# A change to a kernel

A Trainium2 kernel in raw Bass. Each change is traced through the code before it is run; then its result is given, and at the end why.

## The inputs

From the reference program:

~~~python
kernel_name = 'mk_prb_d4_jaxref_r8_1f27cb'
~~~

The reference program's inputs, by name, type and shape:

~~~text
L0_attn_hidden_states: float32 [8, 256, 128]
L0_attn_Wq: float32 [128, 128]
L0_attn_Wk: float32 [128, 128]
L0_attn_Wv: float32 [128, 128]
L0_attn_Wlr: float32 [32, 128]
L0_attn_Wg: float32 [128, 128]
L0_attn_Wo: float32 [128, 128]
L0_attn_cq: float32 [128, 4]
L0_attn_ck: float32 [128, 4]
L0_attn_cv: float32 [128, 4]
L0_attn_W_in_init: float32 [1, 4, 16, 8]
L0_attn_W_out_init: float32 [1, 4, 16, 8]
L0_attn_ln_g: float32 [8]
L0_attn_ln_b: float32 [8]
L0_ffn_ternary_weight: int32 [128, 128]
L0_ffn_bias: float32 [128]
L0_ffn_act_scale: float32 []
L1_attn_W_DQ: float32 [64, 8]
L1_attn_W_UQ: float32 [8, 64]
L1_attn_W_DKV: float32 [128, 8]
L1_attn_W_UKV: float32 [16, 128]
L1_attn_W_QR: float32 [64, 8]
L1_attn_W_KR: float32 [64, 8]
L1_attn_W_O: float32 [8, 8]
L1_attn_q_norm_w: float32 [8]
L1_attn_k_norm_w: float32 [8]
L1_ffn_gate_w: float32 [8, 128]
L1_ffn_expert_w1: float32 [8, 128, 256]
L1_ffn_expert_w2: float32 [8, 256, 128]
L1_ffn_ln_gamma: float32 [128]
L1_ffn_ln_beta: float32 [128]
L2_attn_wq: float32 [128, 128]
L2_attn_wk: float32 [128, 128]
L2_attn_wv: float32 [128, 128]
L2_attn_wo: float32 [128, 128]
L2_attn_bo: float32 [128]
L2_ffn_Wg: float32 [16, 128]
L2_ffn_bg: float32 [16]
L2_ffn_Wgu: float32 [16, 128, 256]
L2_ffn_bgu: float32 [16, 256]
L2_ffn_Wd: float32 [16, 128, 128]
L2_ffn_bd: float32 [16, 128]
L3_attn_g1: float32 [128]
L3_attn_b1: float32 [128]
L3_attn_Wa: float32 [128, 128]
L3_attn_ba: float32 [128]
L3_attn_Wb: float32 [128, 128]
L3_attn_bb: float32 [128]
L3_attn_Wc: float32 [128, 128]
L3_attn_bc: float32 [128]
L3_attn_g2: float32 [128]
L3_attn_b2: float32 [128]
L3_attn_W1: float32 [128, 512]
L3_attn_bm1: float32 [512]
L3_attn_W2: float32 [512, 128]
L3_attn_bm2: float32 [128]
L3_ffn_w_gate: float32 [352, 128]
L3_ffn_w_up: float32 [352, 128]
L3_ffn_w_down: float32 [128, 352]
~~~

## The kernel

This version passes the check below. Parts that the changes do not touch are left out, as marked.

~~~python
import math
from contextlib import ExitStack
import concourse.bass as bass
from concourse import mybir
ALU = mybir.AluOpType
ACT = mybir.ActivationFunctionType
AX = mybir.AxisListType
F32 = mybir.dt.float32
BF16 = mybir.dt.bfloat16
F32R = mybir.dt.float32r
I32 = mybir.dt.int32
B, L, D = 8, 256, 128
H = 16
HD = D // H
P = 128
NT = B * L // P
TPB = L // P
N = B * L
CH = 512
NC = N // CH
TPC = CH // P
LN_EPS = 1e-5
def rep(ap, axis, n):
    shape = list(ap.shape)
    return ap.unsqueeze(axis).to_broadcast(shape[:axis] + [n] + shape[axis:])
# ... lines 26 to 31 left out
class Order:
    def __init__(self, engine, semaphore):
        self.engine, self.semaphore, self.base, self.turn, self.count = engine, semaphore, 0, 0, 0
    def mark(self, instruction):
        self.count += 1
        return instruction.then_inc(self.semaphore, 1)
    def settle(self):
        self.engine.wait_ge(self.semaphore, self.turn + (self.base + self.count))
    def then(self, instruction):
        self.mark(instruction)
        self.settle()
    def enter(self, i, per_turn):
        self.base, self.count, self.turn, self.per_turn = self.base + self.count, 0, i * per_turn, per_turn
    def leave(self, turns):
        assert self.count == self.per_turn, (self.count, self.per_turn)
        self.base, self.count, self.turn = self.base + turns * self.per_turn, 0, 0
# ... lines 48 to 51 left out
        self.xn = self.keep("xn", [P, NT, D])
        self.xnT = self.keep("xnT", [D, N])
        self.eye = self.keep("eye", [P, P])
# ... lines 55 to 58 left out
    def sem(self, name):
        self.sems.append(self.nc.alloc_semaphore(name=name))
        return self.sems[-1]
# ... lines 62 to 65 left out
class Loads:
    def __init__(self, core, local, stage, items):
        self.tensors = {name: local.enter_context(core.nc.sbuf_tensor(f"{stage}_{name}", shape, F32)) for name, shape, _ in items}
        self.items, self.loaded = items, core.sem(f"{stage}_loads")
    def issue(self, sp):
        for name, shape, view in self.items:
            out = self.tensors[name]
            sp.dma_start(out[:, :, :] if len(shape) == 3 else out[:, :], view).then_inc(self.loaded, 16)
    def wait(self, engine):
        engine.wait_ge(self.loaded, 16 * len(self.items))
    def __getitem__(self, name):
        return self.tensors[name]
def load_x(core, x_dram, fast):
    nc, loaded = core.nc, core.sem("x_loaded")
    pool_done = core.sem("x_pool_done")
    with nc.Block() as block:
# ... lines 82 to 90 left out
        def _(pool):
# ... lines 92 to 95 left out
            for eye in (core.eye, core.eye16):
                order.mark(nc.gpsimd.affine_select(
                    out=eye[:, :], in_=eye[:, :], compare_op=ALU.not_equal, fill=1.0,
                    base=0, pattern=[[-1, P]], channel_multiplier=1))
            order.settle()
            order.then(nc.gpsimd.memset(core.head_of[:, :], 1.0))
            for sign, base in ((1, 0), (-1, HD - 1)):
# ... lines 103 to 114 stand in the diff
        eps_col = sb("eps_col", [P, 1])
        turned = [local.enter_context(nc.psum_tensor(f"{name}_turned{i}", [P, CH], F32)) for i in range(2)]
        dve_order = core.sem(f"{name}_dve_order")
# ... lines 118 to 121 left out
        turned_taken = core.sem(f"{name}_turned_taken")
        with nc.Block() as block:
# ... lines 124 to 128 left out
            def _(pool):
                for z in zero:
                    z.zero()
            @block.vector
# ... lines 133 to 141 stand in the diff
                dve.wait_ge(std_ready, 1)
                order.then(nc.vector.reciprocal(rstd[:, :], std[:, :]))
                for t in range(NT):
                    nc.vector.tensor_scalar(dst[:, t, :], src[:, t, :], mean_var[:, t, 0:1], rstd[:, t:t + 1],
                                            ALU.subtract, ALU.mult).then_inc(normed, 1)
# ... lines 147 to 180 left out
class Fast:
    def __init__(self, core, local, weights_dram, taps_dram, w_in_dram, w_out_dram, g_dram, b_dram):
        def sb(n, shape, dtype=F32):
            return local.enter_context(core.nc.sbuf_tensor(f"l0_{n}", shape, dtype))
        self.core, self.weights_dram = core, weights_dram
        self.taps_dram, self.first_drams, self.affine_drams = taps_dram, (w_in_dram, w_out_dram), (g_dram, b_dram)
        self.zeroed, self.weights_in, self.consts_in = core.sem("l0_zeroed"), core.sem("l0_weights_in"), core.sem("l0_consts_in")
        self.firsts_in, self.cleared = core.sem("l0_firsts_in"), core.sem("l0_cleared")
        self.weights = sb("weights", [D, SLOTS, 48])
# ... lines 190 to 192 left out
        self.rows = [sb(f"rows{j}", [P, NCK, B, 2, CK]) for j in range(3)]
# ... lines 194 to 208 left out
    def issue(self, sp):
        for h in range(H):
            own = slice(h * HD, (h + 1) * HD)
            sp.dma_start(self.taps[own, :, :], self.taps_dram[h].rearrange("(j d) t -> d j t", d=HD)).then_inc(self.consts_in, 16)
        for h in range(H):
            own = slice(h * HD, (h + 1) * HD)
            for j, dram in enumerate(self.first_drams):
                sp.dma_start(self.first[own, j, :], dram[h].rearrange("i d -> d i"), allow_slow_non_contiguous=True).then_inc(self.firsts_in, 16)
        for dst, src in zip((self.ln_g, self.ln_b), self.affine_drams):
            sp.dma_start(dst[:, :], src).then_inc(self.firsts_in, 16)
# ... lines 219 to 227 left out
        order.then(pool.affine_select(out=self.norm_back[:, :, :], in_=self.norm_back[:, :, :], compare_op=ALU.not_equal, fill=1.0,
                                      base=0, pattern=[[-H, B], [-1, H], [0, HD]], channel_multiplier=1))
# ... lines 230 to 238 left out
        order.then(pool.affine_select(out=self.token_sel[:, :, :, :], in_=self.token_sel[:, :, :, :], compare_op=ALU.not_equal,
                                      fill=1.0, base=0, pattern=[[-64, 2], [-1, HH], [-HH, 8]], channel_multiplier=1))
        for half in (4, 2, 1):
# ... lines 242 to 246 left out
        order.then(pool.affine_select(out=self.later[:, :], in_=self.later[:, :], compare_op=ALU.is_gt, fill=0.0,
                                      base=0, pattern=[[-1, P]], channel_multiplier=1))
# ... lines 249 to 252 left out
        for j, weights in enumerate((self.w_in, self.w_out)):
# ... lines 254 to 257 left out
        for half in range(2):
# ... lines 259 to 266 left out
def l0_project(core, fast):
# ... lines 268 to 270 left out
    with ExitStack() as local:
        def sb(n, shape):
            return local.enter_context(nc.sbuf_tensor(f"l0p_{n}", shape, F32))
# ... lines 274 to 293 left out
        with nc.Block() as block:
# ... lines 295 to 310 left out
            def _(pe):
                def project(j):
                    weights = fast.project[:, j, :, :].rearrange("p h d -> p (h d)")
# ... lines 314 to 486 left out
        def sb(n, shape):
            return local.enter_context(nc.sbuf_tensor(f"l0s_{n}", shape, F32))
        def ps(n, shape=(P, CH)):
            return local.enter_context(nc.psum_tensor(f"l0s_{n}_ps", list(shape), F32))
        def pair(n, shape):
            return [sb(f"{n}{i}", shape) for i in range(2)]
# ... lines 493 to 505 left out
        turned = pair("turned", [P, 2, P])
        scale, inv, bias = sb("scale", [P, 1]), sb("inv", [P, 1]), sb("bias", [P, D])
        level, spare, mean, square = sb("level", [P, P]), sb("spare", [P, P]), sb("mean", [P, H]), sb("square", [P, H, HD])
# ... lines 509 to 517 left out
        def sem(n):
            return core.sem(f"l0s_{n}")
        drawn = sem("drawn")
        scored, down, exped, ready = ({n: sem(f"{n}_{x}") for n in SETS} for x in ("scored", "down", "exped", "ready"))
# ... lines 522 to 791 left out
        def sb(n, shape, dtype=F32):
            return local.enter_context(nc.sbuf_tensor(f"l0f_{n}", shape, dtype))
        def ps(n, shape):
            return local.enter_context(nc.psum_tensor(f"l0f_{n}", shape, F32))
# ... lines 796 to 799 left out
        gated = sb("gated", [D, N])
        heads = ps("heads", [D, BANKS, PER_BANK, 2, 4, CK])
        gate_ps = [ps(f"gate{i}", [D, CH]) for i in range(2)]
        result = [ps(f"result{i}", [P, TPC, D]) for i in range(2)]
# ... lines 804 to 920 left out
        def sb(n, shape, dtype=F32):
            return local.enter_context(core.nc.sbuf_tensor(f"{stage}r_{n}", shape, dtype))
        self.core, self.experts, self.choices = core, experts, choices
# ... lines 924 to 926 left out
        self.xn = self.sent[0][:, :, 0:D]
        self.rows = sb("rows", [P, self.tiles, columns])
        self.ranks, self.carry = sb("ranks", [P, experts]), sb("carry", [P, experts, NT])
        self.before, self.all = sb("before", [P, P]), sb("all", [P, P])
# ... lines 931 to 933 left out
        self.best, self.spare = sb("best", [P, NT]), sb("spare", [P, NT, experts])
# ... lines 935 to 946 left out
        self.loaded = [core.sem(f"{stage}r_loaded{c}") for c in range(NC)]
    def zero(self):
        pool = self.core.nc.gpsimd
        pool.memset(self.rows[:, :, :], 0.0).then_inc(self.blank, 1)
        pool.wait_ge(self.blank, 1)
        pool.iota(self.rows[:, :, D:D + 1].bitcast(I32), [[P, self.tiles], [1, 1]], base=N * self.choices,
                  channel_multiplier=1).then_inc(self.blank, 1)
        for i in range(self.choices):
            pool.iota(self.sent[i][:, :, D:D + 1].bitcast(I32), [[P, NT], [1, 1]], base=i * N, channel_multiplier=1)
        for e in range(self.experts):
            pool.memset(self.ranks[:, e:e + 1], float(self.experts - e))
        for j in range(self.tiles):
            pool.memset(self.tile_at[:, j:j + 1], float(j * P))
        pool.memset(self.one[:, :], 1.0)
        pool.memset(self.all[:, :], 1.0)
        pool.memset(self.before[:, :], 1.0)
        pool.memset(self.carry[:, :, :], 1.0).then_inc(self.drawn, 1)
        pool.wait_ge(self.drawn, 1)
        pool.memset(self.carry[:, :, 0:1], 0.0)
        pool.affine_select(out=self.before[:, :], in_=self.before[:, :], compare_op=ALU.is_gt, fill=0.0, base=0,
                           pattern=[[1, P]], channel_multiplier=-1).then_inc(self.drawn, 1)
    def issue(self, sp):
        sp.wait_ge(self.blank, 2)
        sp.dma_start(self.rows_dram.rearrange("(t p) d -> p t d", p=P), self.rows[:, :, :]).then_inc(self.blanked, 16)
# ... lines 971 to 1034 left out
        rows = self.rows_dram.rearrange("(t p) d -> p t d", p=P)
# ... lines 1036 to 1053 left out
        def sb(n, shape, dtype=F32):
            return local.enter_context(core.nc.sbuf_tensor(f"l1_{n}", shape, dtype))
# ... lines 1056 to 1073 left out
        def sb(n, shape, dtype=F32):
            return local.enter_context(nc.sbuf_tensor(f"l1p_{n}", shape, dtype))
        def ps(n, shape):
            return local.enter_context(nc.psum_tensor(f"l1p_{n}", shape, F32))
        left, right = ([loads[n] for n in names] for names in (("dq", "dkv", "kr"), ("uq", "ukv", "qr")))
        maps = sb("maps", [D, 4, HD])
        wide = sb("wide", [D, 4 * D + E1])
        gain = loads["gain"]
# ... lines 1082 to 1090 left out
        turned = [ps(f"turned{i}", [P, CH]) for i in range(2)]
# ... lines 1092 to 1100 left out
        turned_made, turned_taken = core.sem("l1p_turned_made"), core.sem("l1p_turned_taken")
# ... lines 1102 to 1261 left out
        def sb(n, shape, dtype=F32):
            return local.enter_context(nc.sbuf_tensor(f"l1a_{n}", shape, dtype))
        def ps(n, shape):
            return local.enter_context(nc.psum_tensor(f"l1a_{n}", shape, F32))
# ... lines 1266 to 1269 left out
        weights = [sb(f"weights{i}", [P, CH]) for i in range(2)]
# ... lines 1271 to 1274 left out
        part = sb("part", [P, TPB, D])
# ... lines 1276 to 1292 left out
        earlier, totals = (out_ps[:, :, :].rearrange("p t d -> p (t d)")[:, i * NT * E1:(i + 1) * NT * E1] for i in range(2))
# ... lines 1294 to 1456 left out
                def finish(b):
                    dve.wait_ge(out_made, (b + 1) * 2)
                    order.then(nc.vector.reciprocal(rsum[:, :, :], out_ps[:, :, D:D + H]))
                    for tile in range(TPB):
                        order.mark(nc.vector.tensor_tensor(part[:, tile, :].rearrange("p (h o) -> p h o", o=HD),
                                                           out_ps[:, tile, 0:D].rearrange("p (h o) -> p h o", o=HD),
                                                           rep(rsum[:, tile, :], 2, HD), ALU.mult))
                    order.settle()
                    rows = core.x[:, bass.ds(b * TPB, TPB), :]
                    order.then(nc.vector.tensor_tensor(rows, rows, part[:, :, :], ALU.add))
# ... lines 1467 to 1497 left out
        def sb(n, shape):
            return local.enter_context(core.nc.sbuf_tensor(f"l1e_{n}", shape, F32))
# ... lines 1500 to 1514 left out
    def wait(self, pe, j):
        if j == 0:
            pe.wait_ge(self.w_in, 32 * self.HELD)
        elif j >= self.HELD:
            pe.wait_ge(self.later_in[j - self.HELD], 32)
def l1_experts(core, lat, route, experts):
# ... lines 1521 to 1523 left out
    with ExitStack() as local:
        def sb(n, shape, dtype=F32):
            return local.enter_context(nc.sbuf_tensor(f"l1e_{n}", shape, dtype))
        def ps(n, shape):
            return local.enter_context(nc.psum_tensor(f"l1e_{n}", shape, F32))
# ... lines 1529 to 1532 left out
        prob, share, scale = sb("prob", [P, NT]), sb("share", [P, NT]), sb("scale", [P, NT])
        done, mixed = sb("done", [P, T, D]), sb("mixed", [P, NT, D])
        stats, mean_var = sb("stats", [P, NT, 6]), sb("mean_var", [P, NT, 2])
        rstd, minus, eps_col = sb("rstd", [P, NT]), sb("minus", [P, NT]), sb("eps_col", [P, 1])
        turned, up, down = ([ps(f"{n}{i}", [P, CH]) for i in range(2)] for n in ("turned", "up", "down"))
# ... lines 1538 to 1540 left out
        turned_made, turned_taken = core.sem("l1e_turned_made"), core.sem("l1e_turned_taken")
        upped, bent = core.sem("l1e_upped"), core.sem("l1e_bent")
        downed, down_taken = core.sem("l1e_downed"), core.sem("l1e_down_taken")
# ... lines 1544 to 1548 left out
        with nc.Block() as block:
# ... lines 1550 to 1602 left out
            def _(act):
# ... lines 1604 to 1615 left out
                for t in range(BY_ACT):
                    nc.scalar.activation(mixed[:, t, :], mixed[:, t, :], ACT.Identity, bias=minus[:, t:t + 1],
                                         scale=rstd[:, t:t + 1]).then_inc(act_normed, 1)
# ... lines 1619 to 1672 left out
ALPHA, CLAMP = 1.702, 7.0
KV = D + H
class Linear:
    def __init__(self, core, local):
        def sb(n, shape, dtype=F32):
            return local.enter_context(core.nc.sbuf_tensor(f"l2_{n}", shape, dtype))
# ... lines 1679 to 1682 left out
class Gated:
    HELD = 20
    def __init__(self, core, local, tiles, wgu_dram, wd_dram):
        def sb(n, shape, dtype=F32):
            return local.enter_context(core.nc.sbuf_tensor(f"l2e_{n}", shape, dtype))
        self.drams = wgu_dram, wd_dram
        self.wgu, self.wd = sb("wgu", [D, self.HELD, 2 * F2]), sb("wd", [F2, self.HELD, D])
        self.index, self.half = sb("index", [P, 1], I32), sb("half", [P, 2])
# ... lines 1691 to 1700 left out
    def wait(self, pe, j):
        if j == 0:
            pe.wait_ge(self.w_in, 32 * self.HELD)
        elif j >= self.HELD:
            pe.wait_ge(self.later_in[j - self.HELD], 32)
def l2_loads(core, local, wq, wkvr, wo, bo, bg, bgu, bd):
    return Loads(core, local, "l2a", [
        ("wq", [D, D], wq), ("wkvr", [D, KVR], wkvr), ("wo", [D, D], wo), ("bo", [P, D], bo.partition_broadcast(P)),
        ("bg", [P, E2], bg.partition_broadcast(P)), ("bgu", [F2, E2, 2], bgu), ("bd", [E2, D], bd)])
def l2_attention(core, lin, loads, route, gated, four):
# ... lines 1711 to 1717 stand in the diff
        wq, wkvr, wo, bo, bg, bgu, bd = (loads[n] for n in ("wq", "wkvr", "wo", "bo", "bg", "bgu", "bd"))
        k = sb("k", [P, NT, D])
        v = sb("v", [P, NT, D + 1])
        low, low_k = ([sb(f"{n}{i}", [P, CH]) for i in range(2)] for n in ("low", "low_k"))
# ... lines 1722 to 1730 left out
        with ExitStack() as first_half, nc.Block() as block:
# ... lines 1732 to 1736 left out
            def _(sp):
                sp.wait_ge(route.tiled, 1)
                for j in range(Gated.HELD // 2):
                    gated.load(sp, route, j)
            @block.gpsimd
            def _(pool):
                nc.gpsimd.iota(gated.index[:, :], [[1, 1]], base=0, channel_multiplier=1).then_inc(indexed, 1)
# ... lines 1744 to 1749 stand in the diff
            @block.tensor
            def _(pe):
                loads.wait(pe)
# ... lines 1753 to 1763 left out
                def sums(b):
# ... lines 1765 to 1866 left out
        with ExitStack() as second_half, nc.Block() as block:
            def ps(n, shape):
                return second_half.enter_context(nc.psum_tensor(f"l2b_{n}", shape, F32))
            attended = [ps(f"attended{i}", [P, TPB, KV]) for i in range(2)]
            turned = [ps(f"turned{i}", [D, L]) for i in range(2)]
            result = [ps(f"result{i}", [P, TPB, D]) for i in range(2)]
# ... lines 1873 to 1878 left out
            order_sem = core.sem("l2b_dve_order")
            attended_made, mean_ready, turned_made, turned_taken, result_made, added = (
# ... lines 1881 to 1938 left out
            def _(act):
                def keep_shares(c):
                    act.wait_ge(share_turned, c + 1)
                    nc.scalar.copy(shareT[:, c * CH:(c + 1) * CH], side[c % 2][0:E2, :]).then_inc(share_kept, 1)
# ... lines 1943 to 1945 left out
                for b in range(B):
                    act.wait_ge(turned_made, b + 1)
                    nc.scalar.copy(meanT[b % 2][:, :], turned[b % 2][:, :]).then_inc(turned_taken, 1)
                    if 1 <= b < NC:
# ... lines 1950 to 1956 stand in the diff
                    nc.vector.tensor_tensor(rows, rows, result[b % 2][:, :, :], ALU.add).then_inc(added, 1)
                for b in range(B):
# ... lines 1959 to 1968 left out
                    if b == 0:
                        dve.wait_ge(bias_chosen, 1)
                        chosen = side[1][:, F2:F2 + 2 * T].rearrange("p (j t) -> p j t", j=2)
                        nc.vector.tensor_scalar_mul(gated.bias[:, 0, :], chosen[:, 0, :], ALPHA).then_inc(bias_ready, 1)
# ... lines 1973 to 1983 stand in the diff
    with ExitStack() as local:
        def sb(n, shape, dtype=F32):
            return local.enter_context(nc.sbuf_tensor(f"l2e_{n}", shape, dtype))
        def ps(n, shape):
            return local.enter_context(nc.psum_tensor(f"l2e_{n}", shape, F32))
        rowsT = [sb(f"rowsT{i}", [D, P]) for i in range(3)]
        bent, lift, hidden = ([sb(f"{n}{i}", [F2, P]) for i in range(2)] for n in ("bent", "lift", "hidden"))
        done = sb("done", [P, T, D])
        mixed = [sb(f"mixed{i}", [P, NT, D]) for i in range(2)]
        turned, gate_ps, up_ps, down = ([ps(f"{n}{i}", [P, CH]) for i in range(2)] for n in ("turned", "gate_ps", "up_ps", "down"))
        dve_order = core.sem("l2e_dve_order")
        turned_made, turned_taken = core.sem("l2e_turned_made"), core.sem("l2e_turned_taken")
        gate_made, up_made, bent_in, lifted, made_hidden = (core.sem(f"l2e_{n}") for n in ("gate_made", "up_made", "bent_in", "lifted", "made_hidden"))
        downed, down_taken = core.sem("l2e_downed"), core.sem("l2e_down_taken")
        with nc.Block() as block:
            @block.sync
            def _(sp):
# ... lines 2001 to 2006 stand in the diff
                for j in range(T):
                    pool.wait_ge(down_taken, j + 1)
                    route.return_rows(done, j)
# ... lines 2010 to 2043 left out
            def _(act):
                for j in range(T):
# ... lines 2046 to 2048 left out
                    nc.scalar.activation(bent[j % 2][:, :], gate_ps[j % 2][:, 0:P], ACT.Silu, bias=gated.bias[:, 0, j:j + 1],
                                         scale=ALPHA).then_inc(bent_in, 1)
# ... lines 2051 to 2054 left out
            def _(dve):
# ... lines 2056 to 2061 left out
                def take_down(j):
                    route.wait_rows(dve, j)
                    dve.wait_ge(downed, j + 1)
                    nc.vector.tensor_scalar(done[:, j, :], down[j % 2][:, 0:P], route.rows[:, j, D + 1:D + 2], None,
                                            ALU.mult).then_inc(down_taken, 1)
# ... lines 2067 to 2069 left out
                for j in range(T):
# ... lines 2071 to 2074 left out
                    if j >= 2:
                        dve.wait_ge(downed, j - 1)
                    nc.vector.scalar_tensor_tensor(hidden[j % 2][:, :], bent[j % 2][:, :], TOP, lift[j % 2][:, :],
                                                   ALU.min, ALU.mult).then_inc(made_hidden, 1)
# ... lines 2079 to 2089 stand in the diff
BLK = 16
KT3 = 3
WIDTHS = [P, P, W3 - 2 * P]
XB, HB = D // BLK, W3 // BLK
# ... lines 2094 to 2099 left out
EXPONENT = 0x7F800000
BELOW_ONE = 1.0 - 2.0 ** -24
GRAIN = 0.75 * 2.0 ** 23
def fp4_scales(nc, order, source, scale, inv):
    order.then(nc.vector.tensor_reduce(scale, source, AX.X, ALU.max, apply_absolute_value=True))
    order.then(nc.vector.tensor_scalar(scale, scale, 1.0 / 6.0, 1e-12, ALU.mult, ALU.max))
    order.then(nc.vector.reciprocal(inv, scale))
    order.then(nc.vector.tensor_scalar_mul(inv, inv, BELOW_ONE))
def fp4_levels(nc, order, source, inv, level, grain, last=True):
    order.then(nc.vector.tensor_tensor(level, source, inv, ALU.mult))
    order.then(nc.vector.tensor_scalar(grain.bitcast(I32), level.bitcast(I32), EXPONENT, None, ALU.bitwise_and))
    order.then(nc.vector.tensor_scalar(grain, grain, 1.0, GRAIN, ALU.max, ALU.mult))
    order.then(nc.vector.tensor_tensor(level, level, grain, ALU.add))
    if last:
        order.then(nc.vector.tensor_tensor(level, level, grain, ALU.subtract))
class Four:
    def __init__(self, core, local, w_gate_dram, w_up_dram, w_down_dram):
        def sb(n, shape, dtype=F32):
            return local.enter_context(core.nc.sbuf_tensor(f"l3q_{n}", shape, dtype))
        self.core, self.drams = core, (w_gate_dram, w_up_dram, w_down_dram)
        self.weights = sb("weights", [P, WB, BLK])
        self.wlevel, self.wgrain = sb("wlevel", [P, WB, BLK]), sb("wgrain", [P, WB, BLK])
# ... lines 2122 to 2128 stand in the diff
            return local.enter_context(core.nc.sbuf_tensor(f"l3q_{n}", shape, dtype))
        self.gate_upT, self.downT = sb("gate_upT", [D, 2 * W3]), sb("downT", [P, KT3, D])
        self.xlevel, self.xgrain = sb("xlevel", [P, NT * XB, BLK]), sb("xgrain", [P, NT * XB, BLK])
        self.xscale, self.xinv = sb("xscale", [P, NT * XB]), sb("xinv", [P, NT * XB])
        self.silu, self.up = ([sb(f"{n}{b}", [P, TPB, W3]) for b in range(B)] for n in ("silu", "up"))
        self.turned, self.taken = core.sem("l3q_turned"), core.sem("l3q_taken")
    def issue(self, sp):
        sp.wait_ge(self.zeroed, 1)
        for part, src in zip(self.rows, self.drams):
            for k, width in enumerate(WIDTHS):
                sp.dma_start(part[0:width, k * XB:(k + 1) * XB, :].rearrange("p b e -> p (b e)"),
                             src[k * P:k * P + width, :]).then_inc(self.loaded, 16)
# ... lines 2141 to 2163 stand in the diff
            for k, width in enumerate(WIDTHS):
                last = nc.tensor.transpose(bank[:, k * P:k * P + width], part[0:width, k * XB:(k + 1) * XB, :].rearrange("p b e -> p (b e)"),
                                           eye[0:width, 0:width])
            last.then_inc(self.turned, 1)
        flat = self.down_rows.rearrange("p b e -> p (b e)")
        for k, width in enumerate(WIDTHS):
            last = nc.tensor.transpose(banks[2][0:width, k * P:(k + 1) * P], flat[:, k * P:k * P + width], eye[:, :])
        last.then_inc(self.turned, 1)
    def take(self, act, banks):
        nc = self.core.nc
        for i in range(2):
            act.wait_ge(self.turned, i + 1)
            nc.scalar.copy(self.gate_upT[:, i * W3:(i + 1) * W3], banks[i][:, 0:W3]).then_inc(self.taken, 1)
        act.wait_ge(self.turned, 3)
        nc.scalar.copy(self.downT[:, 0:2, :].rearrange("p k d -> p (k d)"), banks[2][:, 0:2 * P]).then_inc(self.taken, 1)
        nc.scalar.copy(self.downT[0:WIDTHS[2], 2, :], banks[2][0:WIDTHS[2], 2 * P:3 * P]).then_inc(self.taken, 1)
def l3_norms(core, inner, hT, loads, norms, four):
    nc = core.nc
# ... lines 2182 to 2192 stand in the diff
        with nc.Block() as block:
            @block.sync
            def _(sp):
                for load in loads:
                    load.issue(sp)
            @block.vector
            def _(dve):
# ... lines 2200 to 2217 stand in the diff
                for t in range(NT):
                    nc.vector.tensor_scalar(inner[:, t, :], core.x[:, t, :], mean_var[:, t, 0:1], both[:, t:t + 1],
                                            ALU.subtract, ALU.mult).then_inc(normed, 1)
            @block.scalar
            def _(act):
                four.take(act, banks)
                act.wait_ge(var_ready, 1)
                nc.scalar.activation(std[:, :], mean_var[:, :, 1], ACT.Sqrt, bias=eps_col[:, :]).then_inc(std_ready, 1)
                act.wait_ge(left_ready, 1)
                nc.scalar.activation(left[:, :], left[:, :], ACT.Sqrt, bias=eps_col[:, :]).then_inc(left_rooted, 1)
                loads[0].wait(act)
                for c in range(NC):
                    act.wait_ge(turned_ready, c + 1)
                    nc.scalar.activation(hT[:, c * CH:(c + 1) * CH], turned[c % 2][:, :], ACT.Identity, bias=norms[:, 1:2],
                                         scale=norms[:, 0:1]).then_inc(turned_taken, 1)
# ... lines 2233 to 2238 stand in the diff
                    for j in range(TPC):
                        t = c * TPC + j
                        pe.wait_ge(normed, t + 1)
                        last = nc.tensor.transpose(turned[c % 2][:, j * P:(j + 1) * P], inner[:, t, :], core.eye[:, :])
                    last.then_inc(turned_ready, 1)
def l3_recurrence(core, hT, y, loads, four):
    nc = core.nc
    HALF = NT * XB // 2
    with ExitStack() as local:
        def sb(n, shape, dtype=F32):
            return local.enter_context(nc.sbuf_tensor(f"l3r_{n}", shape, dtype))
# ... lines 2250 to 2253 left out
        gate_ps, up_ps = (local.enter_context(nc.psum_tensor(f"l3r_{n}", [P, TPB, CH], F32)) for n in ("gate", "up"))
        pre = [bank[:, i, :] for bank in (gate_ps, up_ps) for i in range(2)]
        x_turn = local.enter_context(nc.psum_tensor("l3r_x_turn", [D, L], F32))
        turned = [local.enter_context(nc.psum_tensor(f"l3r_turned{i}", [P, TPC, D], F32)) for i in range(2)]
        made, bent = core.sem("l3r_made"), core.sem("l3r_bent")
        dve_order, scanned = core.sem("l3r_dve_order"), core.sem("l3r_scanned")
        turned_made, turned_taken = core.sem("l3r_turned_made"), core.sem("l3r_turned_taken")
        x_leveled, x_ready, x_turned, x_taken, gated, kept = (
            core.sem(f"l3r_{n}") for n in ("x_leveled", "x_ready", "x_turned", "x_taken", "gated", "kept"))
        STEPS = 3 * NC
        with nc.Block() as block:
# ... lines 2265 to 2316 left out
            def _(act):
# ... lines 2318 to 2326 left out
                for b in range(B):
                    if b + 1 < B:
                        if b >= 1:
                            act.wait_ge(gated, 2 * b)
                        take_input(b + 1)
                    for t in range(TPB):
                        act.wait_ge(gated, 2 * b + t + 1)
                        nc.scalar.activation(four.silu[b][:, t, :], gate_ps[:, t, 0:W3], ACT.Silu)
                        nc.scalar.copy(four.up[b][:, t, :], up_ps[:, t, 0:W3]).then_inc(kept, 1)
            @block.vector
            def _(dve):
# ... lines 2338 to 2343 stand in the diff
                    fp4_levels(nc, order, source, rep(four.xinv[:, part], 2, BLK), level, grain, last=False)
                    nc.vector.tensor_tensor(level, level, grain, ALU.subtract).then_inc(x_leveled, 1)
                for c in range(NC):
                    cols = slice(c * CH, (c + 1) * CH)
                    dve.wait_ge(bent, 3 * (c + 1))
                    a, b, gate = abc[:, 0, cols], abc[:, 1, cols], abc[:, 2, cols]
                    order.then(nc.vector.scalar_tensor_tensor(b, a, 1.0, b, ALU.subtract, ALU.mult))
                    for s in range(CH // L):
                        part = slice(c * CH + s * L, c * CH + (s + 1) * L)
                        order.mark(nc.vector.tensor_tensor_scan(state[:, part], abc[:, 0, part], abc[:, 1, part], 0.0,
                                                                ALU.mult, ALU.subtract))
# ... lines 2355 to 2363 stand in the diff
        def sb(n, shape, dtype=F32):
            return local.enter_context(nc.sbuf_tensor(f"l3t_{n}", shape, dtype))
        def pair(n, shape):
            return [sb(f"{n}{i}", shape) for i in range(2)]
        def ps(n, shape):
            return local.enter_context(nc.psum_tensor(f"l3t_{n}", shape, F32))
        w1, w2, bias1, bias2 = (loads[n] for n in ("w1", "w2", "bias1", "bias2"))
# ... lines 2371 to 2383 stand in the diff
            @block.sync
            def _(sp):
                view = out_dram.rearrange("b (s p) d -> p (b s) d", p=P)
                for b in range(B):
                    rows = slice(b * TPB, (b + 1) * TPB)
                    sp.wait_ge(whole, b + 1)
                    sp.dma_start(view[:, rows, :], core.x[:, rows, :]).then_inc(stored, 16)
# ... lines 2391 to 2400 stand in the diff
                        pool.wait_ge(h_turned, b - 1)
                    nc.gpsimd.tensor_tensor(h4[b % 2][:, :, :].rearrange("p t (k e) -> p (t k) e", e=BLK), level[b % 2][:, :, :],
                                            rep(scale[b % 2][:, :], 2, BLK), ALU.mult).then_inc(h_ready, 1)
            @block.tensor
            def _(pe):
                loads.wait(pe)
# ... lines 2407 to 2413 left out
                def descend(c):
# ... lines 2415 to 2421 left out
                    last.then_inc(downed, 1)
                def turn_hidden(b):
                    pe.wait_ge(h_ready, b + 1)
                    if b:
                        pe.wait_ge(h_taken, 2 * b)
                    for t in range(TPB):
                        for k, width in enumerate(WIDTHS):
# ... lines 2429 to 2441 stand in the diff
                    if c + 1 < NC:
                        climb(c + 1)
# ... lines 2444 to 2450 left out
            def _(act):
# ... lines 2452 to 2468 left out
                for b in range(NC, B):
                    take_hidden(b)
# ... lines 2471 to 2480 stand in the diff
                def finish(b):
# ... lines 2482 to 2499 stand in the diff
    return [nc.dram_tensor(f"{stage}_{n}", shape, F32, kind="Internal").ap()
            for n, shape in (("rows", (tiles * P, columns)), ("done", (choices * N + tiles * P, D)))]
def build(nc, io, out_dram):
    with ExitStack() as stack:
        core = Core(nc, stack)
# ... lines 2505 to 2512 left out
        with ExitStack() as local:
# ... lines 2514 to 2516 left out
            loads = l1_loads(core, local, io["l1_dq"], io["l1_uq"], io["l1_dkv"], io["l1_ukv"], io["l1_kr"], io["l1_qr"],
# ... lines 2518 to 2523 left out
        with ExitStack() as last:
            four = Four(core, last, io["l3_w_gate"], io["l3_w_up"], io["l3_w_down"])
            with ExitStack() as local:
                lin = Linear(core, local)
                tiles = 2 * NT + E2 - 1
# ... lines 2529 to 2537 stand in the diff
            four.enter(last)
            norms = loads[0]["norms"]
            inner, y = (last.enter_context(nc.sbuf_tensor(f"l3_{n}", [P, NT, D], F32)) for n in ("inner", "y"))
# ... lines 2541 to 2547 stand in the diff
    g = {k: np.asarray(v) for k, v in inputs.items()}
    out = {"x": g["L0_attn_hidden_states"]}
# ... lines 2550 to 2598 left out
~~~

## The check

Each version is built for the chip and then run in the instruction-level simulator with its race detector on. The run must end, and the outputs must be finite and agree with the reference within bounds. A version can fail by a data race, a semaphore race, a deadlock, NaN or inf, wrong values, a read of memory that it has not written, or a refusal by the build. The simulator fills memory that was never written with NaN and refuses most reads of bytes that still belong to an earlier tile.

## Change 1, to the kernel above

~~~diff
--- before.py
+++ after.py
@@ -103,12 +103,12 @@
                 order.then(nc.gpsimd.affine_select(
                     out=core.head_of[:, :], in_=core.head_of[:, :], compare_op=ALU.is_ge, fill=0.0,
                     base=base, pattern=[[-sign * HD, H]], channel_multiplier=sign))
-def layer_norm(core, name, src, dst, dstT, eps, gain=None, shift=None, ready=None, loads=(), zero=()):
+def layer_norm(core, name, src, dst, dstT, eps, gain=None, shift=None, ready=None, loads=(), zero=(), made_stats=None):
     nc = core.nc
     with ExitStack() as local:
         def sb(n, shape, dtype=F32):
             return local.enter_context(nc.sbuf_tensor(f"{name}_{n}", shape, dtype))
-        stats = sb("stats", [P, NT, 6])
+        stats = made_stats if made_stats is not None else sb("stats", [P, NT, 6])
         mean_var = sb("mean_var", [P, NT, 2])
         std = sb("std", [P, NT])
         rstd = sb("rstd", [P, NT])
@@ -133,9 +133,10 @@
             def _(dve):
                 order = Order(dve, dve_order)
                 order.mark(nc.vector.memset(eps_col[:, :], eps))
-                for t in range(NT):
-                    order.mark(nc.vector.bn_stats(stats[:, t, :], src[:, t, :]))
-                order.settle()
+                if made_stats is None:
+                    for t in range(NT):
+                        order.mark(nc.vector.bn_stats(stats[:, t, :], src[:, t, :]))
+                    order.settle()
                 for t in range(NT):
                     last = nc.vector.bn_aggr(mean_var[:, t, :], stats[:, t, :])
                     order.mark(last) if t < NT - 1 else last.then_inc(var_ready, 1)
@@ -1711,7 +1712,7 @@
     nc = core.nc
     EPS = 1e-6
     T = route.tiles
-    EARLY = 9
+    EARLY = 7
     with ExitStack() as local:
         def sb(n, shape, dtype=F32):
             return local.enter_context(nc.sbuf_tensor(f"l2a_{n}", shape, dtype))
@@ -1744,6 +1745,7 @@
                 nc.gpsimd.memset(v[:, :, D:D + 1], 1.0).then_inc(ones_in, 1)
                 loads.wait(pool)
                 nc.gpsimd.tensor_tensor(core.x[:, :, :], core.x[:, :, :], rep(bo[:, :], 1, NT), ALU.add).then_inc(biased, 1)
+                four.zero()
                 pool.wait_ge(shared, 2)
                 route.spread_rows(0, range(NT))
                 route.spread_rows(1, range(EARLY))
@@ -1950,7 +1952,7 @@
                         keep_shares(b)
             @block.vector
             def _(dve):
-                order, weights_order = Order(dve, order_sem), Order(dve, four.w_order)
+                order = Order(dve, order_sem)
                 def finish(b):
                     dve.wait_ge(result_made, b + 1)
                     rows = core.x[:, b * TPB:(b + 1) * TPB, :]
@@ -1973,11 +1975,9 @@
                         nc.vector.tensor_scalar_add(gated.bias[:, 1, :], chosen[:, 1, :], 1.0).then_inc(bias_ready, 1)
                     if b >= 2:
                         finish(b - 2)
-                    if b < 6:
-                        four.round_part(dve, weights_order, b)
                 finish(B - 2)
                 finish(B - 1)
-def l2_experts(core, route, gated):
+def l2_experts(core, route, gated, four):
     nc = core.nc
     TOP = ALPHA * CLAMP / (1.0 + math.exp(-ALPHA * CLAMP))
     T, HELD = route.tiles, Gated.HELD
@@ -2001,6 +2001,8 @@
                 for j in range(T - HELD):
                     sp.wait_ge(downed, j + 1)
                     gated.load(sp, route, j + HELD)
+                    if j == 4:
+                        four.issue(sp)
                 route.load_results(sp, mixed)
             @block.gpsimd
             def _(pool):
@@ -2079,11 +2081,14 @@
                     if j >= 1:
                         take_down(j - 1)
                 take_down(T - 1)
+                four.round_weights(dve, order)
                 for c in range(NC):
                     dve.wait_ge(route.loaded[c], 32)
                     rows = slice(c * TPC, (c + 1) * TPC)
                     for results in mixed:
                         order.then(nc.vector.tensor_tensor(core.x[:, rows, :], core.x[:, rows, :], results[:, rows, :], ALU.add))
+                    for t in range(c * TPC, (c + 1) * TPC):
+                        order.mark(nc.vector.bn_stats(four.x_stats[:, t, :], core.x[:, t, :]))
 F3 = 4 * D
 FK = F3 // P
 W3 = 352
@@ -2122,7 +2127,9 @@
         self.wscale, self.winv = sb("wscale", [P, WB]), sb("winv", [P, WB])
         self.rows = [self.weights[:, i * KT3 * XB:(i + 1) * KT3 * XB, :] for i in range(2)]
         self.down_rows = self.weights[:, 2 * KT3 * XB:, :]
-        self.loaded, self.zeroed, self.w_order = (core.sem(f"l3q_{n}") for n in ("loaded", "zeroed", "w_order"))
+        self.x_stats, self.y_stats = sb("x_stats", [P, NT, 6]), sb("y_stats", [P, NT, 6])
+        self.mean_var, self.rstd = sb("mean_var", [P, NT, 2]), sb("rstd", [P, NT])
+        self.loaded, self.zeroed = core.sem("l3q_loaded"), core.sem("l3q_zeroed")
     def enter(self, local):
         core = self.core
         def sb(n, shape, dtype=F32):
@@ -2141,23 +2148,15 @@
         sp.dma_start(self.down_rows.rearrange("p b e -> p (b e)"), self.drams[2]).then_inc(self.loaded, 16)
     def zero(self):
         self.core.nc.gpsimd.memset(self.weights[:, :, :], 0.0).then_inc(self.zeroed, 1)
-    def round_part(self, dve, order, part):
+    def round_weights(self, dve, order):
         nc, weights, level, grain = self.core.nc, self.weights[:, :, :], self.wlevel[:, :, :], self.wgrain[:, :, :]
         scale, inv = self.wscale[:, :], self.winv[:, :]
-        if part == 0:
-            dve.wait_ge(self.loaded, 16 * 7)
-            fp4_scales(nc, order, weights, scale, inv)
-        elif part == 1:
-            order.then(nc.vector.tensor_tensor(level, weights, rep(inv, 2, BLK), ALU.mult))
-        elif part == 2:
-            order.then(nc.vector.tensor_scalar(grain.bitcast(I32), level.bitcast(I32), EXPONENT, None, ALU.bitwise_and))
-            order.then(nc.vector.tensor_scalar(grain, grain, 1.0, GRAIN, ALU.max, ALU.mult))
-        elif part == 3:
-            order.then(nc.vector.tensor_tensor(level, level, grain, ALU.add))
-        elif part == 4:
-            order.then(nc.vector.tensor_tensor(level, level, grain, ALU.subtract))
-        else:
-            order.then(nc.vector.tensor_tensor(weights, level, rep(scale, 2, BLK), ALU.mult))
+        dve.wait_ge(self.loaded, 16 * 7)
+        fp4_scales(nc, order, weights, scale, inv)
+        fp4_levels(nc, order, weights, rep(inv, 2, BLK), level, grain)
+        order.then(nc.vector.tensor_tensor(weights, level, rep(scale, 2, BLK), ALU.mult))
+    def join(self, b):
+        return self.core.nc.vector.tensor_tensor(self.up[b][:, :, :], self.silu[b][:, :, :], self.up[b][:, :, :], ALU.mult)
     def turn(self, pe, banks):
         nc, eye = self.core.nc, self.core.eye
         for bank, part in zip(banks, self.rows):
@@ -2182,11 +2181,12 @@
     with ExitStack() as local:
         def sb(n, shape, dtype=F32):
             return local.enter_context(nc.sbuf_tensor(f"l3a_{n}", shape, dtype))
-        stats, mean_var = sb("stats", [P, NT, 6]), sb("mean_var", [P, NT, 2])
-        std, rstd, left, both = (sb(n, [P, NT]) for n in ("std", "rstd", "left", "both"))
+        mean_var, rstd = four.mean_var, four.rstd
+        std, left, both = (sb(n, [P, NT]) for n in ("std", "left", "both"))
         eps_col = sb("eps_col", [P, 1])
         turned = [local.enter_context(nc.psum_tensor(f"l3a_turned{i}", [P, CH], F32)) for i in range(2)]
         banks = [local.enter_context(nc.psum_tensor(f"l3a_weights{i}", [P, CH], F32)) for i in range(3)]
+        spare = local.enter_context(nc.psum_tensor("l3a_spare", [P, CH], F32))
         (dve_order, var_ready, std_ready, left_ready, left_rooted, normed, turned_ready, turned_taken) = (
             core.sem(f"l3a_{n}") for n in ("dve_order", "var_ready", "std_ready", "left_ready", "left_rooted", "normed",
                                            "turned_ready", "turned_taken"))
@@ -2200,18 +2200,12 @@
                 order = Order(dve, dve_order)
                 order.mark(nc.vector.memset(eps_col[:, :], LN_EPS))
                 for t in range(NT):
-                    order.mark(nc.vector.bn_stats(stats[:, t, :], core.x[:, t, :]))
-                order.settle()
-                for t in range(NT):
-                    last = nc.vector.bn_aggr(mean_var[:, t, :], stats[:, t, :])
+                    last = nc.vector.bn_aggr(mean_var[:, t, :], four.x_stats[:, t, :])
                     order.mark(last) if t < NT - 1 else last.then_inc(var_ready, 1)
                 dve.wait_ge(std_ready, 1)
                 order.then(nc.vector.reciprocal(rstd[:, :], std[:, :]))
                 order.then(nc.vector.tensor_tensor(left[:, :], mean_var[:, :, 1], rstd[:, :], ALU.mult))
                 nc.vector.tensor_tensor(left[:, :], left[:, :], rstd[:, :], ALU.mult).then_inc(left_ready, 1)
-                for t in range(NT):
-                    order.mark(nc.vector.tensor_scalar(core.xn[:, t, :], core.x[:, t, :], mean_var[:, t, 0:1], rstd[:, t:t + 1],
-                                                       ALU.subtract, ALU.mult))
                 dve.wait_ge(left_rooted, 1)
                 order.then(nc.vector.reciprocal(both[:, :], left[:, :]))
                 order.then(nc.vector.tensor_tensor(both[:, :], both[:, :], rstd[:, :], ALU.mult))
@@ -2233,6 +2227,8 @@
             @block.tensor
             def _(pe):
                 four.turn(pe, banks)
+                for _ in range(2):
+                    nc.tensor.matmul(spare[:, :], core.eye[:, :], core.xnT[:, 0:CH], start=True, stop=True)
                 for c in range(NC):
                     if c >= 2:
                         pe.wait_ge(turned_taken, c - 1)
@@ -2338,6 +2334,10 @@
                 order = Order(dve, dve_order)
                 for half in range(2):
                     part = slice(half * HALF, (half + 1) * HALF)
+                    for t in range(half * NT // 2, (half + 1) * NT // 2):
+                        order.mark(nc.vector.tensor_scalar(core.xn[:, t, :], core.x[:, t, :], four.mean_var[:, t, 0:1],
+                                                           four.rstd[:, t:t + 1], ALU.subtract, ALU.mult))
+                    order.settle()
                     source = core.xn[:, half * NT // 2:(half + 1) * NT // 2, :].rearrange("p t (k e) -> p (t k) e", e=BLK)
                     level, grain = four.xlevel[:, part, :], four.xgrain[:, part, :]
                     fp4_scales(nc, order, source, four.xscale[:, part], four.xinv[:, part])
@@ -2355,9 +2355,14 @@
                     order.settle()
                     nc.vector.tensor_tensor(state[:, cols], state[:, cols], gate, ALU.mult).then_inc(scanned, 1)
                 for c in range(NC):
+                    dve.wait_ge(kept, 2 * (c + 1))
+                    four.join(c)
                     dve.wait_ge(turned_made, c + 1)
                     rows = slice(c * TPC, (c + 1) * TPC)
                     nc.vector.tensor_tensor(y[:, rows, :], core.xn[:, rows, :], turned[c % 2][:, :, :], ALU.add).then_inc(turned_taken, 1)
+                    dve.wait_ge(turned_taken, c + 1)
+                    for t in range(c * TPC, (c + 1) * TPC):
+                        nc.vector.bn_stats(four.y_stats[:, t, :], y[:, t, :])
 def l3_tail(core, hT, y, loads, four, out_dram):
     nc = core.nc
     with ExitStack() as local:
@@ -2371,13 +2376,13 @@
         hidden = pair("hidden", [P, FK, CH])
         level, grain = pair("level", [P, TPB * HB, BLK]), sb("grain", [P, TPB * HB, BLK])
         scale, inv = pair("scale", [P, TPB * HB]), sb("inv", [P, TPB * HB])
-        h, h4, h4T = sb("h", [P, TPB, W3]), pair("h4", [P, TPB, W3]), pair("h4T", [P, TPB, KT3, P])
-        UPS = 3
+        h4, h4T = pair("h4", [P, TPB, W3]), pair("h4T", [P, TPB, KT3, P])
+        UPS = 2
         up = [ps(f"up{i}", [P, CH]) for i in range(UPS)]
         down = [ps(f"down{i}", [P, TPC, D]) for i in range(2)]
-        turned, result = ps("turned", [P, TPB, TPC, P]), ps("result", [P, TPB, D])
+        turned, result = ps("turned", [P, TPB, TPC, P]), [ps(f"result{i}", [P, TPB, D]) for i in range(2)]
         dve_order, stored = core.sem("l3t_dve_order"), core.sem("x_stored")
-        upped, bent, downed, taken, added = (core.sem(f"l3t_{n}") for n in ("upped", "bent", "downed", "taken", "added"))
+        upped, bent, downed, taken = (core.sem(f"l3t_{n}") for n in ("upped", "bent", "downed", "taken"))
         leveled, h_ready, h_turned, h_taken, result_made, whole = (
             core.sem(f"l3t_{n}") for n in ("leveled", "h_ready", "h_turned", "h_taken", "result_made", "whole"))
         with nc.Block() as block:
@@ -2391,10 +2396,6 @@
                 sp.wait_ge(stored, 16 * B)
             @block.gpsimd
             def _(pool):
-                loads.wait(pool)
-                nc.gpsimd.tensor_tensor(y[:, :, :], y[:, :, :], rep(bias2[:, :], 1, NT), ALU.add).then_inc(added, 1)
-                pool.wait_ge(added, 1)
-                nc.gpsimd.tensor_tensor(core.x[:, :, :], core.x[:, :, :], y[:, :, :], ALU.add).then_inc(added, 1)
                 for b in range(B):
                     pool.wait_ge(leveled, b + 1)
                     if b >= 2:
@@ -2429,13 +2430,16 @@
                             last = nc.tensor.transpose(turned[0:width, t, k, :], h4[b % 2][:, t, k * P:k * P + width], core.eye[:, :])
                     last.then_inc(h_turned, 1)
                 def project(b):
-                    pe.wait_ge(h_taken, 2 * (b + 1))
-                    if b:
-                        pe.wait_ge(whole, b)
+                    if b >= 2:
+                        pe.wait_ge(whole, b - 1)
+                    sums = result[b % 2]
                     for t in range(TPB):
+                        nc.tensor.matmul(sums[:, t, :], core.eye[:, :], y[:, b * TPB + t, :], start=True, stop=False)
+                        nc.tensor.matmul(sums[:, t, :], core.eye[:, :], bias2[:, :], start=False, stop=False)
+                        pe.wait_ge(h_taken, 2 * (b + 1))
                         for k, width in enumerate(WIDTHS):
-                            last = nc.tensor.matmul(result[:, t, :], h4T[b % 2][0:width, t, k, :], four.downT[0:width, k, :],
-                                                    start=k == 0, stop=k == KT3 - 1)
+                            last = nc.tensor.matmul(sums[:, t, :], h4T[b % 2][0:width, t, k, :], four.downT[0:width, k, :],
+                                                    start=False, stop=k == KT3 - 1)
                     last.then_inc(result_made, 1)
                 climb(0)
                 for c in range(NC):
@@ -2471,10 +2475,7 @@
             @block.vector
             def _(dve):
                 order = Order(dve, dve_order)
-                blocks = h[:, :, :].rearrange("p t (k e) -> p (t k) e", e=BLK)
                 def take_down(c):
-                    if c == 0:
-                        dve.wait_ge(added, 2)
                     dve.wait_ge(downed, c + 1)
                     rows = core.x[:, c * TPC:(c + 1) * TPC, :]
                     nc.vector.tensor_tensor(rows, rows, down[c % 2][:, :, :], ALU.add).then_inc(taken, 1)
@@ -2482,18 +2483,22 @@
                     dve.wait_ge(result_made, b + 1)
                     dve.wait_ge(taken, b // 2 + 1)
                     rows = core.x[:, b * TPB:(b + 1) * TPB, :]
-                    nc.vector.tensor_tensor(rows, rows, result[:, :, :], ALU.add).then_inc(whole, 1)
+                    nc.vector.tensor_tensor(rows, rows, result[b % 2][:, :, :], ALU.add).then_inc(whole, 1)
+                finished = ((), (), (), (0,), (1,), (2,), (3, 4), (5,))
                 for b in range(B):
                     i = b % 2
-                    order.then(nc.vector.tensor_tensor(h[:, :, :], four.silu[b][:, :, :], four.up[b][:, :, :], ALU.mult))
-                    if 2 <= b < 2 + NC:
-                        take_down(b - 2)
+                    if b >= NC:
+                        order.then(four.join(b))
                     if b >= 2:
-                        finish(b - 2)
                         dve.wait_ge(h_ready, b - 1)
+                    blocks = four.up[b][:, :, :].rearrange("p t (k e) -> p (t k) e", e=BLK)
                     fp4_scales(nc, order, blocks, scale[i][:, :], inv[:, :])
                     fp4_levels(nc, order, blocks, rep(inv[:, :], 2, BLK), level[i][:, :, :], grain[:, :, :], last=False)
                     nc.vector.tensor_tensor(level[i][:, :, :], level[i][:, :, :], grain[:, :, :], ALU.subtract).then_inc(leveled, 1)
+                    if 2 <= b < 2 + NC:
+                        take_down(b - 2)
+                    for done in finished[b]:
+                        finish(done)
                 finish(B - 2)
                 finish(B - 1)
 def scratch(nc, stage, tiles, choices, columns):
@@ -2529,9 +2534,9 @@
                 route = Route(core, local, "l2", E2, 2, D + 2, scratch(nc, "l2", tiles, 2, D + 2))
                 gated = Gated(core, local, tiles, io["l2_wgu"], io["l2_wd"])
                 loads = l2_loads(core, local, io["l2_wq"], io["l2_wkvr"], io["l2_wo"], io["l2_bo"], io["l2_bg"], io["l2_bgu"], io["l2_bd"])
-                layer_norm(core, "l2_norm", core.x, route.xn, core.xnT, LN_EPS, loads=[loads, route, four], zero=[four, route])
+                layer_norm(core, "l2_norm", core.x, route.xn, core.xnT, LN_EPS, loads=[loads, route], zero=[route])
                 l2_attention(core, lin, loads, route, gated, four)
-                l2_experts(core, route, gated)
+                l2_experts(core, route, gated, four)
             core.next_layer()
             loads = l3_loads(core, last, io["l3_norms"], io["l3_w_abc"], io["l3_b_abc"], io["l3_w1"], io["l3_w2"],
                              io["l3_bm1"], io["l3_bm2"])
@@ -2541,7 +2546,7 @@
             hT = last.enter_context(nc.sbuf_tensor("l3_hT", [D, N], F32))
             l3_norms(core, inner, hT, loads, norms, four)
             l3_recurrence(core, hT, y, loads[1], four)
-            layer_norm(core, "l3_norm2", y, inner, hT, LN_EPS, gain=norms[:, 2:3], shift=norms[:, 3:4])
+            layer_norm(core, "l3_norm2", y, inner, hT, LN_EPS, gain=norms[:, 2:3], shift=norms[:, 3:4], made_stats=four.y_stats)
             l3_tail(core, hT, y, loads[2], four, out_dram)
 def lay_out(inputs):
     import numpy as np
~~~

### Trace

1. Hunks in order.
- `layer_norm`: new `made_stats`; skips its own `bn_stats` and `settle`.
- `l2_attention`: `EARLY` 9 to 7; pool runs `four.zero()`; DVE loses `weights_order` and `round_part`.
- `l2_experts`: SP calls `four.issue(sp)` at `j == 4`; DVE calls `round_weights`, then `bn_stats` into `four.x_stats`.
- `Four`: adds `x_stats`, `y_stats`, `mean_var`, `rstd`; drops `w_order`; adds `join`.
- `l3_norms`: aggregates `x_stats`, no longer writes `core.xn`; PE writes a `spare` bank twice.
- `l3_recurrence`: DVE writes `core.xn`, runs `join(c)` for 4 chunks, and `bn_stats` of `y`.
- `l3_tail`: `h` gone; `UPS` 3 to 2; `result` becomes a pair; y and bias2 enter by matmul; `finished` table; pool additions gone.
- `build`: call sites.

2. Weight loads. `four.zero()` increments `zeroed` once on pool in the attention's first block. `issue` begins `sp.wait_ge(self.zeroed, 1)`, so the loads follow the memset. The loop `for j in range(T - HELD)` has T = 32 + E2 - 1 and HELD = 20, so at least 12 trips and j = 4 occurs. `issue` makes 2*3 + 1 = 7 DMAs, and `round_weights` waits `16 * 7`. Can DVE's wait block the loads? SP at j = 4 needs `downed` 5; the later loads need up to `downed` T - HELD. DVE reaches `round_weights` after `take_down(T - 1)`, so nothing SP needs before issuing lies behind that wait. The rounding uses `order.then` throughout and the weights are next read by `turn` in another block. Closed.

3. Names of the semaphores. `loaded` and `zeroed` are now consumed before `core.next_layer()`, while `turned` and `taken` are made in `enter`, after it. No printed wait on `w_order` remains, since its only printed user went with `round_part`.

4. `x_stats`. Each chunk c adds both `mixed` results with `order.then`, then reads tiles 4c to 4c+3. The second add is settled before the first `bn_stats`. The next writer of `core.x` is `take_down`, much later. Chunks 0..3 cover all 16 tiles, and `l3_norms` reads all 16. The last marks are unsettled at the block's end; the stats are consumed in the later `l3_norms` block. Unsettled last instructions before a block's end already occur in `round_part`'s neighbour `finish`, whose `added` increment alone follows it; the block's closing code is not printed.

5. `eps_col` without a settle. In `l3_norms` and in `layer_norm` with `made_stats`, the memset is marked, then 16 `bn_aggr` follow and the last increments `var_ready`. ACT waits `var_ready` and reads `eps_col`. The Trainium skill calls the VectorE queue strict FIFO and says a held-back next operation waits for the pipe to drain, and an engine-attached increment fires at completion. The increment on the sixteenth later instruction therefore comes after the memset; the same ordering carries aggregates 0..14 to ACT. `bn_aggr` itself reads stats from an earlier block.

6. `core.xn` moved. Half 0 writes tiles 0..7 and half 1 writes 8..15; `order.settle()` precedes `source`. `mean_var` and `rstd` live in `Four`, so they outlast `l3a`. `y` reads `core.xn` in the same engine after both settles. No read of `core.xn` is printed in `l3_norms` after the removal. Closed.

7. `join(c)`: `dve.wait_ge(kept, 2 * (c + 1))`. ACT increments `kept` once per tile, two per b, after the Silu and on the copy that follows it. For c = 0, `kept` = 2 means both tiles of `silu[0]` and `up[0]`; for c = 3, 8. Silu precedes the copy in ACT's strict FIFO. In-place multiplication has identical elementwise indices for input and output.

8. Does that wait close a cycle? DVE now needs gate products of b = c before releasing `turned[c % 2]`. PE's lines are left out. If PE issued `turned` for c = 2 before the gate products of b = 0, it would need `turned_taken` 1, which needs `kept` 2, a cycle. If gates precede or alternate with the turns, there is none: turn 2 needs only `kept` 2. ACT's `take_input` waits `gated`, independent of `turned_taken`. X levelling is put before the scans on DVE, which makes the gate inputs available early. The deciding lines are unprinted, so this is a risk, not a finding.

9. `y_stats`. The add increments `turned_taken` to c+1, and DVE waits for exactly that before `bn_stats`, so no stale `y` read. Tiles 4c to 4c+3 over four trips cover 16. `layer_norm` with `y_stats` then reads them under `made_stats`.

10. `spare`. PSUM in `l3a`: 2 + 3 + 1 = 6 banks. `core.xnT[:, 0:CH]` was written by `l2_norm`; output 512 fp32 is one bank; nothing reads it. Legal.

11. Tail PSUM. `up` 2, `down` 2, `turned` 2*4*128 fp32 = 4096 bytes = 2 banks, `result` two of 1024 bytes. Could `result0` and `result1` share a bank and collide, DVE reading one while PE writes the other? `l2b` allocates `attended` of 2*144*4 = 1152 bytes twice; packed tightly, an output in the second would straddle banks, which one matmul output may not do. That points to bank-rounded tensors: 2+2+2+2 = 8, exactly full.

12. Accumulation in `project`. For t = 0: y with `start=True`, bias2, then three widths, the last `stop`. Only then does t = 1 start and clear the bank's bits; t = 0 is finished, its data kept. `eye.T @ y` gives y, and `bias2` is [P, D] as `rep(bias2[:, :], 1, NT)` used it. `loads.wait(pe)` covers bias2. The total is x + down + y + bias2 + projection, the same sum as before.

13. `result` reuse. `project(2)` waits `whole` 1, i.e. `finish(0)` read `result[0]`; `project(7)` waits 6, `finish(5)`. Correct parity.

14. DVE order. `take_down` at b = 2..5; finishes 0 at b=3, 1 at 4, 2 at 5, 3 and 4 at 6, 5 at 7, then 6, 7. `finish(2)` needs `taken` 2, made at b = 3; `finish(4)` needs 3, made at b = 4; `finish(6)` needs 4, made at 5. All eight occur in order, so `sp.wait_ge(whole, b + 1)` holds. The pool's removed `added` wait went with its only writer.

15. Cycle with PE: `project(b)` needs `finish(b-2)`, in DVE trip b+1 (6 for b = 6, 7 for b = 7). That trip needs at most `take_down(b-1)`. Formerly `project(b)` needed `finish(b-1)`, placed after the same `take_down(b-1)`. The extra `leveled` work needs `h_ready` b, whose pool trip b-1 needs `h_turned` b-2, earlier than `project(b)`'s own hidden. No new cycle.

16. Slots. `level[i]` and `scale[i]` are rewritten after `h_ready` b-1, meaning pool trip b-2 is done. `inv` was last read by a settled instruction; `grain`'s last read is the previous `leveled` subtract, with four settled operations before its rewrite. `four.up[b]` has no later writer. W3 = 352 = 22*16, so the block view is exact.

17. `UPS` 2: `climb` and ACT's counterpart are left out; no printed line shows a hard 3. `EARLY` 7 likewise has its remainder unprinted. Space: new Four buffers are 384+384+128+64 = 960 bytes, and `h` returns 2816 bytes in the tail; the total cannot be formed.

18. Weighing. No printed line fails. The riskiest new access is the in-place `join(c)` in the recurrence, closed on data by `dve.wait_ge(kept, 2 * (c + 1))`; its possible cycle with unprinted PE order is the main remaining risk, followed by the slot counts under `UPS` 2. The forecast is a pass.

Verdict before the run: it passes the check (chance of passing: 80 in 100).

### Result

The version passed the check. It also gave the right result on a Trainium2 chip.

## Why change 1 passed

A near version failed with a data race:

~~~text
PsumBankConflict: PSUM bank conflict (core 0): DVE READ(l3t_result) and the earlier PE WRITE(l3t_result) both use PSUM bank 7, partitions 0-31, and nothing orders them: the earlier instruction is PE instruction #3956 and engine DVE is only synchronized with PE instructions through #3948.
Prior Instruction I-12053 :  PE Matmult out=[dt.float32@l3t_result_set+256:[[512, 128], [1, 128]]] in=[dt.float32@l3m_bias2_set:[[128, 128], [1, 128]], dt.float32@eye_set:[[128, 128], [1, 128]]] start_tensor_calc=False stop_tensor_calc=False tile_size=(128, 128) tile_position=(0, 0) 
[cut]
~~~

From that version to this one:

~~~diff
--- before.py
+++ after.py
@@ -2378,8 +2378,8 @@
         scale, inv = pair("scale", [P, TPB * HB]), sb("inv", [P, TPB * HB])
         h4, h4T = pair("h4", [P, TPB, W3]), pair("h4T", [P, TPB, KT3, P])
-        UPS = 3
+        UPS = 2
         up = [ps(f"up{i}", [P, CH]) for i in range(UPS)]
         down = [ps(f"down{i}", [P, TPC, D]) for i in range(2)]
-        turned, result = ps("turned", [P, TPB, TPC, P]), ps("result", [P, 2, TPB, D])
+        turned, result = ps("turned", [P, TPB, TPC, P]), [ps(f"result{i}", [P, TPB, D]) for i in range(2)]
         dve_order, stored = core.sem("l3t_dve_order"), core.sem("x_stored")
         upped, bent, downed, taken = (core.sem(f"l3t_{n}") for n in ("upped", "bent", "downed", "taken"))
@@ -2433,5 +2433,5 @@
                     if b >= 2:
                         pe.wait_ge(whole, b - 1)
-                    sums = result[:, b % 2, :, :]
+                    sums = result[b % 2]
                     for t in range(TPB):
                         nc.tensor.matmul(sums[:, t, :], core.eye[:, :], y[:, b * TPB + t, :], start=True, stop=False)
@@ -2484,5 +2484,5 @@
                     dve.wait_ge(taken, b // 2 + 1)
                     rows = core.x[:, b * TPB:(b + 1) * TPB, :]
-                    nc.vector.tensor_tensor(rows, rows, result[:, b % 2, :, :], ALU.add).then_inc(whole, 1)
+                    nc.vector.tensor_tensor(rows, rows, result[b % 2][:, :, :], ALU.add).then_inc(whole, 1)
                 finished = ((), (), (), (0,), (1,), (2,), (3, 4), (5,))
                 for b in range(B):
~~~

The easiest place to break was the overlap of `project(b)` with `finish(b - 1)`. PE waits only `pe.wait_ge(whole, b - 1)`, so `finish(b - 2)` is done but `finish(b - 1)` may still be reading.

That is safe only if the two buffers lie in different PSUM banks. The line that ensures it is `[ps(f"result{i}", [P, TPB, D]) for i in range(2)]`. The total is exactly full: `up` 2, `down` 2, `turned` 2, `result` 2, which is why `UPS = 2`.

The near version kept both buffers in one tensor, `ps("result", [P, 2, TPB, D])`: 512 fp32, 2048 bytes, one bank. Its message shows PE writing `l3t_result_set+256` from `l3m_bias2_set`, which is `sums[:, 0, :]` for an odd b, while DVE reads bank 7. DVE is synchronized only through PE #3948 and the write is #3956. The DVE read is likely `finish` of the preceding even b; the message does not name its trip.

The rule is the PSUM page's: two engines may not use one bank and quadrant at once, even in disjoint columns; the message reports the same. By that page the near version could raise `PSUM_COLLISION` on a chip, if the two accesses overlapped in time (not run).

The trace in hindsight. Steps 11 and 13 decided it: separate banks, then reuse by parity.

Step 16 is false in one count: "with four settled operations before its rewrite". There are five, the four of `fp4_scales` and the level product of `fp4_levels`, or six where b >= NC runs `join`. Its conclusion stands.

Step 11 inferred bank rounding from the sizes of another stage; the near message and this pass support separate banks for separate tensors. Steps 8 and 17 left the PE order against `kept`, `UPS = 2` and `EARLY = 7` open on left-out lines. The simulator pass and the chip run show no hang or wrong value from them here. Step 4's close on the block's end also rested on left-out code.

To carry over. When an accumulator is doubled so that TensorE fills one half while VectorE reads the other, check that the halves lie in different PSUM banks, and count all banks of the stage, since disjoint columns of one bank still collide.
